# A change to a kernel

A Trainium2 kernel in raw Bass. Each change is traced through the code before it is run; then its result is given, and at the end why.

## The inputs

From the reference program:

~~~python
kernel_name = 'mk_prb_d1_jaxref_r4_321df6'
_drawn_inputs = setup_inputs
def setup_inputs(seed: int=0):
    np.random.seed(seed)
    _w = jnp.asarray
    def _L0_attn_setup():
        import jax, jax.numpy as jnp
        import numpy as np
        NUM_HEADS = 16
        ROPE_BASE = 10000.0
        def _rotate_half(x):
            half = x.shape[-1] // 2
            x1, x2 = (x[..., :half], x[..., half:])
            return jnp.concatenate((-x2, x1), axis=-1)
        def _rope_cos_sin(seq_len, dim, dtype):
            inv_freq = 1.0 / ROPE_BASE ** (jnp.arange(0, dim, 2, dtype=jnp.float32) / dim)
            t = jnp.arange(seq_len, dtype=jnp.float32)
            freqs = jnp.einsum('i,j->ij', t, inv_freq)
            emb = jnp.concatenate((freqs, freqs), axis=-1)
            return (emb.astype(dtype), None)
        key = jax.random.key(seed)
        k1, k2, k3 = jax.random.split(key, 3)
        B, S, D = (4, 256, 512)
        return {'hidden_states': jax.random.normal(k1, (B, S, D), dtype=jnp.float32), 'w_qkv': jax.random.normal(k2, (3 * D, D), dtype=jnp.float32) * 0.02, 'b_qkv': jax.random.normal(k3, (3 * D,), dtype=jnp.float32) * 0.02}
    _L0_attn_in = _L0_attn_setup()
    def _L0_ffn_setup():
        import jax, jax.numpy as jnp
        import numpy as np
        GROUP_SIZE = 64
        def ternary_quant(w_fp32, g=GROUP_SIZE):
            w = w_fp32.astype(jnp.bfloat16)
            w_g = w.reshape(-1, g)
            scale = jnp.clip(jnp.mean(jnp.abs(w_g), axis=-1, keepdims=True), 1e-08, None)
            q = jnp.clip(jnp.round(w_g / scale), -1, 1)
            w_hat = (q * scale).reshape(w.shape)
            return w + jax.lax.stop_gradient(w_hat - w)
        def rms_norm(x):
            eps = jnp.finfo(x.dtype).eps.astype(jnp.float32)
            xf = x.astype(jnp.float32)
            inv = jax.lax.rsqrt(jnp.mean(xf * xf, axis=-1, keepdims=True) + eps)
            return (xf * inv).astype(x.dtype)
        key = jax.random.key(seed)
        k1, k2, k3 = jax.random.split(key, 3)
        B, S, D = (2, 512, 512)
        H = 4 * D
        x = jax.random.normal(k1, (B, S, D), dtype=jnp.float32).astype(jnp.bfloat16)
        w_gate_up = jax.random.normal(k2, (2 * H, D), dtype=jnp.float32) * 0.02
        w_proj = jax.random.normal(k3, (D, H), dtype=jnp.float32) * 0.02
        return {'x': x, 'w_gate_up': w_gate_up, 'w_proj': w_proj}
    _L0_ffn_in = _L0_ffn_setup()
    _d = {'L0_attn_hidden_states': _L0_attn_in['hidden_states'], 'L0_attn_w_qkv': _L0_attn_in['w_qkv'], 'L0_attn_b_qkv': _L0_attn_in['b_qkv'], 'L0_ffn_w_gate_up': _L0_ffn_in['w_gate_up'], 'L0_ffn_w_proj': _L0_ffn_in['w_proj']}
    _x0 = _d['L0_attn_hidden_states']
    _d['L0_attn_hidden_states'] = jax.random.normal(jax.random.fold_in(jax.random.key(seed), 1), (1, 4096, 512), dtype=_x0.dtype)
    del _x0
    return _d
def setup_inputs(seed=0):
    import zlib
    import numpy as np
    out = dict(_drawn_inputs(seed))
    spreads = {}
    factors = {'L0_attn_w_qkv': 2.983, 'L0_attn_b_qkv': 3.284}
    for name, (base, spread) in spreads.items():
        noise = np.random.default_rng([zlib.crc32(name.encode()), seed]).standard_normal(out[name].shape)
        drawn = base * np.exp(spread * noise) if base else spread * noise
        out[name] = jnp.asarray(drawn.astype(out[name].dtype))
    for name, factor in factors.items():
        out[name] = (out[name] * factor).astype(out[name].dtype)
    return out
~~~

## The kernel

This version passes the check below. Parts that the changes do not touch are left out, as marked.

~~~python
import itertools
from contextlib import ExitStack
import numpy as np
import concourse.bass as bass
from concourse import mybir
ALU = mybir.AluOpType
ACT = mybir.ActivationFunctionType
AX = mybir.AxisListType
F32 = mybir.dt.float32
F32R = mybir.dt.float32r
BF16 = mybir.dt.bfloat16
P = 128
T = 4096
D = 512
HEADS = 16
HD = D // HEADS
HID = 4 * D
G = 512
NG = T // G
TPG = G // P
NT = T // P
KT = D // P
HT = HID // P
QKT = 2 * D // P
QUANT = 2 * HID * KT * P // P + HT * D
QC = QUANT // G
QPG = QC // NG
QGROUP = 64
GU_COLS = 2 * HT * KT * P
DMA = 16
MASKED = -1.0e30
SCALE = 1.0 / float(np.sqrt(np.float32(HD)))
LN_EPS = 1e-5
RMS_EPS = float(np.finfo(np.float32).eps)
ROT = [(i + HD // 2) % HD for i in range(HD)]
def declare(nc):
    dram = lambda name, shape, dt: nc.dram_tensor(name, shape, dt, kind="Internal").ap()
    return dict(
        xn=dram("xn_split", [NG, 2, P, KT, G], F32),
        wt=dram("w_ternary", [NG, P, QPG * G], F32),
        qk=dram("qk_split", [2, 2, HEADS // 8, 2, P, T], F32),
        v=dram("v_tokens", [NT, P, D], F32),
        y=dram("y_heads", [HEADS, P, NT, HD], F32),
    )
class Own:
    def __init__(self, eng, sem, start=0):
        self.eng, self.sem, self.start, self.n = eng, sem, start, 0
    def step(self, ins):
        self.later(ins)
        self.wait()
    def later(self, ins):
        self.n += 1
        ins.then_inc(self.sem, 1)
    def wait(self):
        self.eng.wait_ge(self.sem, self.start + self.n)
def constants(nc, ctx, K):
# ... lines 57 to 63 stand in the diff
    K["ones_hd"] = sb("ones_hd", [P, HD], F32)
    K["const_step"] = ctx.enter_context(nc.semaphore("const_step"))
    K["const_ready"] = ctx.enter_context(nc.semaphore("const_ready"))
# ... lines 67 to 79 stand in the diff
            own.step(pool.memset(K["block1"][0:QGROUP, 0:QGROUP], 1.0))
            own.step(pool.memset(K["block1"][QGROUP:P, QGROUP:P], 1.0))
# ... lines 82 to 92 stand in the diff
                                            compare_op=ALU.not_equal, fill=1.0, base=-HD * a,
                                            pattern=[[-1, HD]], channel_multiplier=1))
def project(nc, K, S, x, w_qkv, b_qk, b_v, rope, w_mlp):
    cols = QPG * G
    SLOTS = TPG + QKT
    CHUNKS = NG * QPG
    PJ = 4
    EB = 4
    WB = 4
    HALVES = 2
    KPH = QPG // HALVES
    BROWS = 33
    BIAS = 16 * DMA
    LAST = NG * SLOTS + 5
    STATS, MEAN, ROOT, APPLY, TURN, HIGH, LOW = 10, 9, 7, 5, 3, 2, 2
    assert KT * 3 * D == 2 * cols
    chunk_at = {15 * n // 8: n for n in range(CHUNKS)}
    def started(u):
        return None if u < 0 else chunk_at.get(u)
    def tile_of(u):
        return (u // SLOTS, u % SLOTS) if 0 <= u < NG * SLOTS else (None, None)
    def rows_of(u):
        g, s = tile_of(u)
        return (g, s - TPG) if g is not None and s >= TPG else (None, None)
    def next_group(u, lead):
        g, s = divmod(u + lead, SLOTS)
        return g if s == 0 and 0 < g < NG else None
    ctx = ExitStack()
    with ctx:
        sb = lambda name, shape, dt: ctx.enter_context(nc.sbuf_tensor(name, shape, dt))
        ps = lambda name, shape, dt: ctx.enter_context(nc.psum_tensor(name, shape, dt))
        sem = lambda name: ctx.enter_context(nc.semaphore(name))
        w_hi = sb("w_hi", [P, KT, 3 * D], F32R)
        w_lo = sb("w_lo", [P, KT, 3 * D], F32R)
        xg = [sb(f"xg{b}", [P, TPG, D], F32) for b in range(2)]
        stats = sb("stats", [P, TPG, 6], F32)
        mv = sb("mv", [P, TPG, 2], F32)
        ve = sb("ve", [P, TPG], F32)
        sd = sb("sd", [P, TPG], F32)
        r1 = sb("r1", [P, TPG], F32)
        r2 = sb("r2", [P, TPG], F32)
        r3 = sb("r3", [P, TPG], F32)
        r4 = sb("r4", [P, TPG], F32)
        rstd = sb("rstd", [P, TPG], F32)
        nmr = sb("nmr", [P, TPG], F32)
        x_hi = [sb(f"x_hi{b}", [P, KT, G], F32R) for b in range(2)]
        x_lo = [sb(f"x_lo{b}", [P, KT, G], F32R) for b in range(2)]
        bqk = sb("bqk", [P, QKT], F32)
        bv = sb("bv", [BROWS, D], F32)
        bvr = sb("bvr", [BROWS, D], F32R)
        bvh = sb("bvh", [BROWS, D], F32R)
        ones_r = sb("ones_r", [BROWS, P], F32R)
        cs = [sb(f"cs{b}", [P, 2, G], F32) for b in range(2)]
        vt = [sb(f"vt{t}", [P, D], F32) for t in range(TPG)]
        cross = [sb(f"cross{b}", [P, G], F32) for b in range(2)]
        er = [sb(f"er{b}", [P, G], F32) for b in range(EB)]
        e_hi = [sb(f"e_hi{b}", [P, G], F32R) for b in range(EB)]
        e_lo = [sb(f"e_lo{b}", [P, G], F32R) for b in range(EB)]
        wq = [sb(f"wq{b}", [P, cols], F32) for b in range(2)]
        wqo = sb("wqo", [P, cols], F32R)
        wb = [sb(f"wb{b}", [P, G], BF16) for b in range(WB)]
        wa = [sb(f"wa{b}", [P, G], BF16) for b in range(WB)]
        wg = [sb(f"wg{b}", [P, G], BF16) for b in range(WB)]
        wm = [sb(f"wm{b}", [P, G], BF16) for b in range(2)]
        wo = [sb(f"wo{b}", [P, G], BF16) for b in range(WB)]
        wc = sb("wc", [P, G], BF16)
        wk = sb("wk", [P, G], BF16)
        wks = sb("wks", [P, G], BF16)
        wh = sb("wh", [P, G], BF16)
        tr = [ps(f"tr{b}", [P, KT, P], F32) for b in range(2)]
        pj = [ps(f"pj{b}", [P, G], F32) for b in range(PJ)]
        qs = [ps(f"qs{b}", [P, G], F32) for b in range(2)]
        wv_loaded = sem("wv_loaded")
        wqk_loaded = [sem(f"wqk_loaded{k}") for k in range(KT)]
        w_hi_ready, w_split = sem("w_hi_ready"), sem("w_split")
        bias_loaded, bv_loaded = sem("bias_loaded"), sem("bv_loaded")
        bvr_set, bvh_ready, bvr_ready = sem("bvr_set"), sem("bvh_ready"), sem("bvr_ready")
        x_loaded = [sem(f"x_loaded{b}") for b in range(2)]
        cs_loaded = [sem(f"cs_loaded{b}") for b in range(2)]
        wq_loaded = [sem(f"wq_loaded{b}") for b in range(2)]
# ... lines 173 to 198 left out
        def _(sp):
# ... lines 200 to 226 left out
            for ab in range(2):
                for c in range(2):
                    for hh in range(4):
                        to, frm = 64 * c + 16 * hh, 32 * hh + 16 * (hh % 2 ^ ab)
                        sp.dma_start(bqk[to:to + 16, ab:QKT:2], b_qk[frm:frm + 16, c:QKT:2],
# ... lines 232 to 270 left out
        def _(dve):
            own = Own(dve, dve_step)
            def norm_stats(g):
                b = g % 2
                dve.wait_ge(x_loaded[b], DMA * (g // 2 + 1))
                for t in range(TPG):
                    last = dve.bn_stats(stats[:, t, :], xg[b][:, t, :])
                own.later(last)
            def norm_mean(g):
                own.wait()
                dve.sem_inc(gate, 1)
                for t in range(TPG):
                    last = dve.bn_aggr(mv[:, t, :], stats[:, t, :])
                own.step(last)
                if g >= 1:
                    dve.wait_ge(sd_ready, g)
                dve.tensor_scalar(ve[:, :], mv[:, :, 1], LN_EPS, None, ALU.add).then_inc(var_ready, 1)
            def norm_root(g, step):
# ... lines 289 to 296 left out
                elif step == 2:
                    own.later(dve.scalar_tensor_tensor(out=r3[:, :], in0=r2[:, :], scalar=1.0, in1=sd[:, :],
                                                       op0=ALU.mult, op1=ALU.add))
# ... lines 300 to 313 left out
            def straight(g, e):
# ... lines 315 to 321 left out
                own.later(dve.scalar_tensor_tensor(out=er[e % EB][:, :], in0=pj[(TPG + e) % PJ][:, :],
                                                   scalar=bqk[:, e:e + 1], in1=cs[g % 2][:, 0, :],
                                                   op0=ALU.add, op1=ALU.mult))
            def crossed(g, e):
# ... lines 326 to 328 left out
                dve.scalar_tensor_tensor(out=cross[e % 2][:, :], in0=pj[(TPG + e) % PJ][:, :],
                                         scalar=bqk[:, e:e + 1], in1=cs[g % 2][:, 1, :],
                                         op0=ALU.add, op1=ALU.mult).then_inc(e_read, 1)
            def turned(g, e):
                own.wait()
                dve.wait_ge(e_read, QKT * g + (e | 1) + 1)
                dve.tensor_tensor(er[e % EB][:, :], er[e % EB][:, :], cross[1 - e % 2][:, :],
                                  ALU.subtract if e % 2 else ALU.add).then_inc(er_ready, 1)
# ... lines 337 to 344 left out
            def ternary(n, step):
# ... lines 346 to 360 left out
                else:
                    if n >= WB:
                        dve.wait_ge(wqo_ready, n - WB + 1)
                    dve.tensor_tensor(wo[j][:, :], wb[j][:, :], wks[:, :], ALU.add).then_inc(wo_ready, 1)
# ... lines 365 to 377 left out
            for k in range(KT):
                dve.wait_ge(w_hi_ready, k + 2)
                for ab in range(2):
                    last = dve.tensor_tensor(kept(w_lo, k, ab), halves(k, ab), kept(w_hi, k, ab).bitcast(F32),
                                             ALU.subtract)
                last.then_inc(w_split, 1)
# ... lines 384 to 439 left out
        def _(act):
# ... lines 441 to 445 left out
            def norm_apply(g, half):
                b = g % 2
                act.wait_ge(rstd_ready, g + 1)
                for t in (2 * half, 2 * half + 1):
                    last = act.activation(xg[b][:, t, :], xg[b][:, t, :], ACT.Identity, bias=nmr[:, t:t + 1],
                                          scale=rstd[:, t:t + 1])
                last.then_inc(xn_ready, 1)
# ... lines 453 to 497 left out
            for k in range(KT):
                act.wait_ge(wqk_loaded[k], DMA)
                for ab in range(2):
                    last = act.activation(kept(w_hi, k, ab), halves(k, ab), ACT.Copy)
                last.then_inc(w_hi_ready, 1)
# ... lines 503 to 536 left out
        def _(pe):
# ... lines 538 to 543 left out
            def transposes(g, t):
# ... lines 545 to 548 left out
                for k in range(KT):
                    last = pe.transpose(tr[t % 2][:, k, :], xg[g % 2][:, t, k * P:(k + 1) * P], K["ident"][:, :])
                last.then_inc(tr_ready, 1)
            def v_tile(g, t):
# ... lines 553 to 559 left out
                for k in range(KT):
# ... lines 561 to 563 left out
                    last = pe.matmul(out, x_lo[b][:, k, tok], w_hi[:, k, wv], start=False, stop=(k == KT - 1))
                last.then_inc(v_ready, 1)
            def rows(g, e):
# ... lines 567 to 569 left out
                for k in range(KT):
                    pe.matmul(out, half_rows(w_hi, k, e), x_hi[b][:, k, :], start=(k == 0), stop=False)
                    pe.matmul(out, half_rows(w_hi, k, e), x_lo[b][:, k, :], start=False, stop=False)
                    last = pe.matmul(out, half_rows(w_lo, k, e), x_hi[b][:, k, :], start=False, stop=(k == KT - 1))
                last.then_inc(e_ready, 1)
# ... lines 575 to 600 left out
def shared(nc, K):
    ctx = K["scope"] = ExitStack()
    K["cols"] = ctx.enter_context(nc.sbuf_tensor("cols", [P, GU_COLS], F32R))
    K["qk_loaded"] = [ctx.enter_context(nc.semaphore(f"qk_loaded{b}")) for b in range(2)]
    K["kst"] = [K["cols"][:, b * T:(b + 1) * T] for b in range(2)]
    K["qst"] = [K["cols"][:, (2 + b) * T:(3 + b) * T] for b in range(2)]
def load_half_rows(sp, K, S, h, i):
    b, ab, part = h % 2, i // 6, i % 3
    block = slice(HD // 2 * (h % 8), HD // 2 * (h % 8 + 1))
    if i % 6 < 3:
        rows, hl = ((0, 0), (1, 0), (2, 1))[part]
        dst, qk = K["qst"][b], 0
    else:
        rows, hl = ((0, 0), (1, 1), (2, 0))[part]
        dst, qk = K["kst"][b], 1
    to = slice(rows * HD + HD // 2 * ab, rows * HD + HD // 2 * (ab + 1))
    sp.dma_start(dst[to, :].bitcast(F32), S["qk"][qk, hl, h // 8, ab, block, :]).then_inc(K["qk_loaded"][b], DMA)
def mlp(nc, K, S, x):
    shared(nc, K)
    ctx = ExitStack()
    with ctx:
        sb = lambda name, shape, dt: ctx.enter_context(nc.sbuf_tensor(name, shape, dt))
        ps = lambda name, shape, dt: ctx.enter_context(nc.psum_tensor(name, shape, dt))
        sem = lambda name: ctx.enter_context(nc.semaphore(name))
# ... lines 625 to 700 left out
        def _(pe):
            pe.sem_inc(ss_ready, 1)
            def group(g, first):
                for j in range(HT):
                    for u in range(2):
# ... lines 706 to 715 left out
                        for k in range(KT):
                            w = gu_wt[:, at + k * P:at + (k + 1) * P]
                            pe.matmul(out, w, x_hi[:, k, :], start=(k == 0), stop=False)
                            last = pe.matmul(out, w, x_lo[:, k, :], start=False, stop=(k == KT - 1))
                        last.then_inc(gu_ready, 1)
                for t in range(TPG):
                    tok = slice(t * P, (t + 1) * P)
                    pe.wait_ge(y_ready, TPG * g + t + 1)
                    for j in range(HT):
# ... lines 725 to 731 left out
                        last = pe.matmul(pr[t % 2][:, :], h_lo[:, j, tok], w, start=False, stop=(j == HT - 1))
                    last.then_inc(pr_ready, 1)
                    if t == 0:
                        pe.wait_ge(sqa_step, HT * (g + 1) + 2)
                        for s in range(TPG):
                            last = pe.matmul(pss[:, s:s + 1], sqa[:, s * P:(s + 1) * P], K["ones_hd"][:, 0:1],
                                             start=True, stop=True)
                        last.then_inc(ss_ready, 1)
# ... lines 740 to 760 left out
        def _(pool):
            pool.sem_inc(sqa_step, 2)
            with pool.Fori(0, NG) as g:
                for j in range(HT):
# ... lines 765 to 769 left out
                    else:
                        pool.wait_ge(sqa_step, HT * g + j + 2)
                        pool.tensor_tensor(sqa[:, :], sqa[:, :], sq[j % 2][:, :], ALU.add).then_inc(sqa_step, 1)
        DVE_STEPS = 5
        @block.vector
        def _(dve):
# ... lines 776 to 778 left out
            with dve.Fori(0, NG) as g:
# ... lines 780 to 793 left out
                dve.tensor_scalar(ms[:, :], pss[:, :], 1.0 / HID, RMS_EPS, ALU.mult, ALU.add).then_inc(ms_ready, 1)
# ... lines 795 to 797 left out
                own.step(dve.scalar_tensor_tensor(out=r3[:, :], in0=r2[:, :], scalar=1.0, in1=sd[:, :],
                                                  op0=ALU.mult, op1=ALU.add))
# ... lines 800 to 802 left out
                for t in range(TPG):
                    dve.wait_ge(pr_ready, TPG * g + t + 1)
                    dve.wait_ge(y_stored[t % 2], (TPG // 2 * g + t // 2 + 1) * DMA)
                    dve.scalar_tensor_tensor(out=yt[t % 2][:, :], in0=pr[t % 2][:, :], scalar=inv[:, t:t + 1],
                                             in1=xr[:, t, :], op0=ALU.mult, op1=ALU.add).then_inc(y_ready, 1)
def attend(nc, K, S, out):
# ... lines 809 to 812 left out
    MAXES = TPG * QUADS
    LEAD = 16
    ROW_LEADS = (5, 4, 3)
    AHEAD = LEAD * TPG
    RING = 10
    GROUPS = 4
    BANKS = 3
    FOLD_LAG = 3
    ROWS = 3 * HD
    MROWS = 2
    LOADS = 12 * DMA
    PIECES = 8
    VT = NT // PIECES
    LOAD_AT = 5
    quads = [(h, k, g, q) for h in range(HEADS) for k, g in enumerate(ORDER) for q in range(g + 1)]
    chunks = [(h, k, g, t, c) for h in range(HEADS) for k, g in enumerate(ORDER) for t in range(TPG)
              for c in range(g + 1)]
    ends = {chunks.index((h, k, g, TPG - 1, g)): NG * h + k for h in range(HEADS) for k, g in enumerate(ORDER)}
    begins = [quads.index((h, k, g, 0)) for h in range(HEADS) for k, g in enumerate(ORDER)]
    def diagonal(n):
        return quads[n][3] == quads[n][2]
    def pooled(n):
        _, _, g, q = quads[n]
        return q < (g - 1 if g in SUMMED else g)
    values_by = [0]
    adds_by = [0]
    for n in range(RUN):
        values_by.append(values_by[-1] + (not diagonal(n)))
        adds_by.append(adds_by[-1] + pooled(n))
    copied_by = [0]
    for h in range(HEADS):
        for g in ORDER:
            copied_by.append(copied_by[-1] + (g > 0))
    def freed(n):
        kk = NG * quads[n][0] + quads[n][1]
        return 0 if pooled(n) else kk + 1
    def coming(n):
        return [p for p in range(AHEAD + TPG * n, AHEAD + TPG * (n + 1)) if p < len(chunks)]
    ended = {}
    for n in range(RUN):
        for p in coming(n):
            if p in ends:
                ended[n] = ends[p]
    ahead_groups = sum(at < AHEAD for at in ends)
    fold_after, turn_in = {}, {}
    for n in range(RUN - 1):
        if diagonal(n):
            at = max([n + FOLD_LAG] + [f + 2 for f in fold_after])
            if at + 2 < RUN:
                fold_after[at], turn_in[at + 1] = n, n
    tail = [n for n in range(RUN) if diagonal(n) and n not in fold_after.values()]
    def together(n):
        _, _, g, q = quads[n]
        if q == g or (q % 2 == 0 and q < g - 1):
            return []
        return [n - 1, n] if q % 2 else [n]
    def group(n):
        return NG * quads[n][0] + quads[n][1]
    def free(n):
        return n not in fold_after and n not in turn_in and n - 1 not in turn_in
    rows_at, limit = {}, RUN
    for n in sorted(ended, reverse=True):
        kk = ended[n]
        at = next(at for lead in ROW_LEADS for at in range(min(limit - 1, begins[kk] - lead), n + 2, -1) if free(at))
        rows_at[at], limit = kk, at
    ctx = ExitStack()
    with K["scope"], ctx:
        sb = lambda name, shape, dt: ctx.enter_context(nc.sbuf_tensor(name, shape, dt))
        ps = lambda name, shape, dt: ctx.enter_context(nc.psum_tensor(name, shape, dt))
        sem = lambda name: ctx.enter_context(nc.semaphore(name))
        kst, qst, qk_loaded = K["kst"], K["qst"], K["qk_loaded"]
        vh = [sb(f"vh{b}", [P, NT, HD], F32) for b in range(2)]
        yh = [sb(f"yh{b}", [P, NT, HD], F32) for b in range(2)]
        pt = [sb(f"p{b}", [P, TPG, G], F32) for b in range(RING)]
        pmax = [sb(f"pmax{b}", [P, TPG, NG], F32) for b in range(2)]
        gmax = [sb(f"gmax{b}", [P, TPG], F32) for b in range(GROUPS)]
        nm = [sb(f"nm{b}", [P, MROWS, TPG], F32R) for b in range(GROUPS)]
        acc = [sb(f"acc{b}", [P, 2, G], F32) for b in range(GROUPS)]
        ot = [sb(f"ot{b}", [P, G], F32) for b in range(GROUPS)]
# ... lines 892 to 904 stand in the diff
        mx_ready, mx_read = sem("mx_ready"), sem("mx_read")
        gmax_ready = sem("gmax_ready")
        nm_ready, nmt_ready, line_ready = sem("nm_ready"), sem("nmt_ready"), sem("line_ready")
        row_loaded = [sem(f"row_loaded{b}") for b in range(GROUPS)]
        st_ready, p_ready = sem("st_ready"), sem("p_ready")
        pv_done = sem("pv_done")
        sum_done = sem("sum_done")
        o_copied = sem("o_copied")
        fold_done = sem("fold_done")
        fold_read = sem("fold_read")
        folded_ready = sem("folded_ready")
        turn_done = sem("turn_done")
        out_ready = sem("out_ready")
        dve_step, pool_step = sem("a_dve_step"), sem("a_pool_step")
        pool_gate = sem("pool_gate")
        block = ctx.enter_context(nc.Block())
        def width(n, j):
            return slice(j * P if diagonal(n) else 0, G)
        @block.sync
        def _(sp):
            out_v = out.rearrange("(t p) (h d) -> h p t d", p=P, d=HD)
            def load_values(h, i):
                t = slice(i * VT, (i + 1) * VT)
                sp.dma_start(vh[h % 2][:, t, :], S["v"][t, :, h * HD:(h + 1) * HD].rearrange("n p d -> p n d")).then_inc(v_loaded[h % 2], DMA)
            def load_y(h):
                sp.dma_start(yh[h % 2][:, :, :], S["y"][h]).then_inc(y_loaded[h % 2], DMA)
            def store_out(h, i):
                t = slice(i * VT, (i + 1) * VT)
                sp.dma_start(out_v[h][:, t, :], yh[h % 2][:, t, :]).then_inc(out_stored[h % 2], DMA)
            def spread(kk):
                b, h, g = kk % GROUPS, kk // NG, ORDER[kk % NG]
                sp.wait_ge(line_ready, kk + 1)
                sp.dma_start(qst[h % 2][ROWS:ROWS + MROWS, g * G:(g + 1) * G].bitcast(F32),
                             lines[b][:, :].bitcast(F32)).then_inc(row_loaded[b], DMA)
            for i in range(PIECES):
                load_values(0, i)
            load_y(0)
            for kk in range(ahead_groups):
                spread(kk)
            for n in range(RUN):
                h, at = n // QUADS, n % QUADS
                if n in rows_at:
                    spread(rows_at[n])
                if LOAD_AT <= at < LOAD_AT + 12 and h + 1 < HEADS:
                    sp.wait_ge(p_ready, TPG * n)
                    if at == LOAD_AT and h >= 1:
                        sp.wait_ge(fold_done, NG * h)
                    load_half_rows(sp, K, S, h + 1, at - LOAD_AT)
                i = at - LOAD_AT - 12
                if 0 <= i < PIECES and h + 1 < HEADS:
                    sp.wait_ge(p_ready, TPG * n)
                    load_values(h + 1, i)
                i = at - LOAD_AT - 12 - PIECES
                if 0 <= i < PIECES and h >= 1:
                    sp.wait_ge(p_ready, TPG * n)
                    sp.wait_ge(out_ready, h)
                    store_out(h - 1, i)
                if at == QUADS - 1 and h + 1 < HEADS:
                    if h >= 1:
                        sp.wait_ge(out_stored[(h - 1) % 2], PIECES * DMA * ((h - 1) // 2 + 1))
                    load_y(h + 1)
            sp.wait_ge(out_ready, HEADS)
            for i in range(PIECES):
                store_out(HEADS - 1, i)
            for b in range(2):
                sp.wait_ge(out_stored[b], PIECES * HEADS // 2 * DMA)
        @block.tensor
        def _(pe):
            def max_chunk(p):
                h, _, g, t, kc = chunks[p]
                b = h % 2
                q = slice(g * G + t * P, g * G + (t + 1) * P)
                w = (t + 1) * P if kc == g else G
                if p % MAXES == 0:
# ... lines 979 to 990 stand in the diff
                             K["ident"][:, :]).then_inc(nmt_ready, 1)
            def scores(n, j):
                h, _, g, q = quads[n]
                m, b = TPG * n + j, h % 2
                if j == 0 and q == 0:
                    kk = group(n)
                    pe.wait_ge(row_loaded[kk % GROUPS], DMA * (kk // GROUPS + 1))
                if m >= BANKS:
                    pe.wait_ge(p_ready, m - BANKS + 1)
                kb, w, bank = TPG * q + j, width(n, j), st[m % BANKS]
                last = pe.matmul(bank[:, w], kst[b][0:ROWS + MROWS, kb * P:(kb + 1) * P],
                                 qst[b][0:ROWS + MROWS, g * G + w.start:(g + 1) * G], start=True, stop=q < g)
                if q == g:
                    last = pe.matmul(bank[:, w.start:w.start + P], K["identr"][:, :], K["mask_k"][:, :],
                                     start=False, stop=True)
                last.then_inc(st_ready, 1)
            def values(n):
                h, k, g, q = quads[n]
                pe.wait_ge(p_ready, TPG * (n + 1))
                if q == 0 and k == 0:
                    pe.wait_ge(v_loaded[h % 2], PIECES * DMA * (1 + h // 2))
                if q == 0 and copied_by[group(n)] > 0:
                    pe.wait_ge(o_copied, copied_by[group(n)])
                for j in range(TPG):
                    last = pe.matmul(pv[j * HD:(j + 1) * HD, :], vh[h % 2][:, TPG * q + j, :], pt[n % RING][:, j, :],
                                     start=(q == 0), stop=(q == g - 1), skip_group_check=True)
                last.then_inc(pv_done, 1)
            def fold_group(n):
                h, _, g, _ = quads[n]
                kk, p = group(n), pt[n % RING]
                pe.wait_ge(p_ready, TPG * (n + 1))
                if g > 0:
                    pe.wait_ge(o_copied, copied_by[kk + 1])
                    for t in range(TPG):
                        pe.matmul(num[t * HD:(t + 1) * HD, :], K["fold"][:, :], ot[kk % GROUPS][:, t * P:(t + 1) * P],
                                  start=True, stop=False, skip_group_check=True)
                for s in range(TPG + 1):
                    for c in range(TPG):
                        tile = slice(c * HD, (c + 1) * HD)
                        if s <= c:
                            j, t = s, c
                            last = pe.matmul(num[tile, :], vh[h % 2][:, TPG * g + j, :], p[:, j, t * P:(t + 1) * P],
                                             start=(g == 0 and j == 0), stop=(j == t), skip_group_check=True)
                        else:
                            j, t = s - c - 1, TPG - 1 - c
                            last = pe.matmul(den[tile, :], K["ones_hd"][:, :], p[:, j, t * P:(t + 1) * P],
                                             start=(j == 0), stop=(g == 0 and j == t), skip_group_check=True)
                if g in SUMMED:
                    for j in range(TPG):
                        for c in range(TPG):
                            t = TPG - 1 - c
                            pe.matmul(den[c * HD:(c + 1) * HD, :], K["ones_hd"][:, :],
                                      pt[(n - 1) % RING][:, j, t * P:(t + 1) * P], start=False, stop=False,
                                      skip_group_check=True)
                if g > 0:
                    pe.wait_ge(sum_done, adds_by[n])
                    for half in range(2):
                        for c in range(TPG):
                            t = TPG - 1 - c
                            last = pe.matmul(den[c * HD:(c + 1) * HD, :], K["ones_hd"][:, :],
                                             acc[kk % GROUPS][:, half, t * P:(t + 1) * P], start=False,
                                             stop=(half == 1), skip_group_check=True)
                last.then_inc(fold_done, 1)
            def turn_group(n):
                pe.wait_ge(folded_ready, group(n) + 1)
                for k in range(2):
                    last = pe.transpose(turned[:, k, :], folds[:, k * P:(k + 1) * P], K["ident"][:, :])
                last.then_inc(turn_done, 1)
            waiting = []
            for p in range(AHEAD):
                max_chunk(p)
                if p in ends:
                    waiting.append((p + BANKS + 1, ends[p]))
                if waiting and (p == waiting[0][0] or p == AHEAD - 1):
                    kk = waiting.pop(0)[1]
                    if kk >= 1:
                        pe.wait_ge(line_ready, kk)
                    turn_maxima(kk)
            assert not waiting
            pe.wait_ge(ones_set, 2)
# ... lines 1071 to 1075 left out
                for j in range(TPG):
                    if n + 1 < RUN:
                        scores(n + 1, j)
                    if j < len(ahead):
                        max_chunk(ahead[j])
                if n in rows_at:
                    pe.wait_ge(line_ready, rows_free)
                    if folds_free > 0:
                        pe.wait_ge(fold_read, folds_free)
                    turn_maxima(rows_at[n])
                    rows_free = rows_at[n] + 1
                if n in turn_in:
                    turn_group(turn_in[n])
                for m in together(n):
                    values(m)
                if n in fold_after:
                    pe.wait_ge(line_ready, rows_free)
                    if folds_free > 0:
                        pe.wait_ge(fold_read, folds_free)
                    fold_group(fold_after[n])
                    folds_free = group(fold_after[n]) + 1
            for n in tail:
                pe.wait_ge(fold_read, folds_free)
                fold_group(n)
                turn_group(n)
                folds_free = group(n) + 1
        @block.scalar
        def _(act):
            def lines_of(kk):
                b = kk % GROUPS
                act.wait_ge(nmt_ready, kk + 1)
                if kk >= GROUPS:
                    act.wait_ge(row_loaded[b], DMA * (kk // GROUPS))
                act.activation(lines[b][:, :], misc[0:MROWS * TPG, 0:P], ACT.Copy).then_inc(line_ready, 1)
            def exps(n, blocks):
                old = n - RING
                for j in blocks:
                    act.wait_ge(st_ready, TPG * n + j + 1)
                    if j == 0 and old >= 0:
                        if freed(old) > 0:
                            act.wait_ge(fold_done, freed(old))
                        else:
                            act.wait_ge(pv_done, values_by[old + 1])
                            act.wait_ge(sum_done, adds_by[old + 1])
                    w = width(n, j)
                    act.activation(pt[n % RING][:, j, w], st[(TPG * n + j) % BANKS][:, w], ACT.Exp,
                                   scale=SCALE).then_inc(p_ready, 1)
            def copy_products(n):
                kk = group(n)
                act.wait_ge(pv_done, values_by[n + 1])
                if kk >= GROUPS:
                    act.wait_ge(fold_done, kk - GROUPS + 1)
                act.activation(ot[kk % GROUPS][:, :], pv[:, :], ACT.Copy).then_inc(o_copied, 1)
            def unload_fold(n):
                kk = group(n)
                act.wait_ge(fold_done, kk + 1)
                if kk >= 1:
                    act.wait_ge(turn_done, kk)
                act.activation(folds[:, :], misc[:, 0:2 * P], ACT.Copy).then_inc(folded_ready, 1)
            for kk in range(ahead_groups):
                lines_of(kk)
            exps(0, range(TPG))
            for n in range(RUN):
                if n + 1 < RUN:
                    exps(n + 1, range(0, 2))
                if n in turn_in:
                    unload_fold(turn_in[n])
                if n >= 1 and diagonal(n) and quads[n][2] > 0:
                    copy_products(n - 1)
                if n + 1 < RUN:
                    exps(n + 1, range(2, TPG))
                if n in rows_at:
                    lines_of(rows_at[n])
            for n in tail:
                unload_fold(n)
        @block.vector
        def _(dve):
            own = Own(dve, dve_step)
            def max_chunk(p):
# ... lines 1155 to 1161 stand in the diff
                dve.wait_ge(mx_read, p + 1)
                if kk >= GROUPS:
                    dve.wait_ge(nm_ready, kk - GROUPS + 1)
                dve.tensor_reduce(gmax[kk % GROUPS][:, :], pmax[kk % 2][:, :, 0:g + 1], axis=AX.X, op=ALU.max,
                                  negate=True).then_inc(gmax_ready, 1)
            def add_output(n, step):
                h, k, g, _ = quads[n]
                kk = group(n)
                products, totals = (turned[:, s, :].rearrange("p (t d) -> p t d", d=HD) for s in range(2))
                if step == 0:
                    dve.wait_ge(turn_done, kk + 1)
                    own.later(dve.reciprocal(rec[:, :], totals[:, :, 0]))
                    return
                if step == 1:
                    own.wait()
                    if k == 0:
                        dve.wait_ge(y_loaded[h % 2], DMA * (h // 2 + 1))
                for t in (2 * step - 2, 2 * step - 1):
                    y = yh[h % 2][:, TPG * g + t, :]
                    last = dve.scalar_tensor_tensor(out=y, in0=products[:, t, :], scalar=rec[:, TPG - 1 - t:TPG - t],
                                                    in1=y, op0=ALU.mult, op1=ALU.add)
                if step == 2:
                    last.then_inc(fold_read, 1)
# ... lines 1185 to 1190 stand in the diff
                    group_max(p - 1)
            for n in range(RUN):
                ahead = coming(n)
                for j in range(TPG):
                    if j < len(ahead):
                        max_chunk(ahead[j])
                        if ahead[j] - 1 in ends:
                            group_max(ahead[j] - 1)
                    if j < 3 and n - 1 in turn_in:
                        add_output(turn_in[n - 1], j)
                if not ahead and len(chunks) - 1 in coming(n - 1):
                    group_max(len(chunks) - 1)
            for n in tail:
                for step in range(3):
# ... lines 1205 to 1210 stand in the diff
            own = Own(pool, pool_step)
            def add(out, a, b):
                own.step(pool.tensor_tensor(out, a, b, ALU.add))
            def negate(kk):
                parts, m = nm[kk % GROUPS], gmax[kk % GROUPS]
                pool.wait_ge(gmax_ready, kk + 1)
                if kk >= GROUPS:
                    pool.wait_ge(nmt_ready, kk - GROUPS + 1)
                pool.sem_inc(pool_gate, 1)
                own.step(pool.tensor_copy(parts[:, 0, :], m[:, :]))
                pool.tensor_tensor(parts[:, 1, :], m[:, :], parts[:, 0, :].bitcast(F32),
                                   ALU.subtract).then_inc(nm_ready, 1)
            for kk in range(ahead_groups):
                negate(kk)
            for n in range(RUN):
                if n - 1 in ended:
                    negate(ended[n - 1])
                if not pooled(n):
                    continue
                _, _, g, q = quads[n]
                kk = group(n)
                e, a = pt[n % RING], acc[kk % GROUPS]
                if q == 0:
                    pool.wait_ge(p_ready, TPG * n + 4)
                    if kk >= GROUPS:
                        pool.wait_ge(fold_done, kk - GROUPS + 1)
                    add(a[:, :, :], e[:, 0:2, :], e[:, 2:4, :])
                else:
                    pool.wait_ge(p_ready, TPG * n + 2)
                    add(a[:, :, :], a[:, :, :], e[:, 0:2, :])
                    pool.wait_ge(p_ready, TPG * n + 4)
                    add(a[:, :, :], a[:, :, :], e[:, 2:4, :])
                pool.sem_inc(sum_done, 1)
def _rope_tables():
    inv = (np.float32(1.0) / np.power(np.float32(10000.0), np.arange(0, HD, 2, dtype=np.float32) / np.float32(HD))).astype(np.float32)
    ang = np.arange(T, dtype=np.float32)[:, None] * inv[None, :]
    ang = np.concatenate([ang, ang], axis=1).astype(np.float32)
    sign = np.where(np.arange(HD) < HD // 2, -1.0, 1.0).astype(np.float32)
    both = np.stack([np.cos(ang), np.sin(ang) * sign], axis=0)
    rows = np.tile(both, (1, 1, P // HD))
    return np.ascontiguousarray(rows.reshape(2, NG, G, P).transpose(1, 3, 0, 2)).astype(np.float32)
def build(nc, x, w_qkv, b_qk, b_v, w_mlp, rope, out):
    S = declare(nc)
    K = {}
    xv = x.rearrange("(g t p) d -> g p t d", t=TPG, p=P)
    ctx = ExitStack()
    with ctx:
        constants(nc, ctx, K)
        project(nc, K, S, xv, w_qkv, b_qk, b_v, rope, w_mlp)
        mlp(nc, K, S, xv)
        attend(nc, K, S, out)
def kernel(L0_attn_hidden_states, L0_attn_w_qkv, L0_attn_b_qkv, L0_ffn_w_gate_up, L0_ffn_w_proj):
    import concourse.bacc as _bacc
    from concourse.bass_utils import run_bass_kernel_spmd as _run
    x = np.ascontiguousarray(np.asarray(L0_attn_hidden_states).reshape(T, D))
    w = np.asarray(L0_attn_w_qkv).reshape(HEADS, 3, HD, KT, P).transpose(4, 3, 1, 0, 2)
    w_qkv = np.ascontiguousarray(w.reshape(P, KT * 3 * D))
    b = np.asarray(L0_attn_b_qkv).reshape(HEADS, 3, HD).transpose(1, 0, 2)
    b_qk = np.ascontiguousarray(b[:2].reshape(QKT, P).T)
    b_v = np.ascontiguousarray(b[2].reshape(1, D))
    gu = np.asarray(L0_ffn_w_gate_up).reshape(2, HT, P, KT, P).transpose(4, 1, 0, 3, 2).reshape(P, GU_COLS)
    pr = np.asarray(L0_ffn_w_proj).reshape(D, HT, P).transpose(2, 1, 0).reshape(P, HT * D)
    w_mlp = np.concatenate([gu, pr], axis=1).reshape(P, NG, QPG * G).transpose(1, 0, 2)
    arrays = {"x": x, "w_qkv": w_qkv, "b_qk": b_qk, "b_v": b_v, "w_mlp": np.ascontiguousarray(w_mlp), "rope": _rope_tables()}
    nc = _bacc.Bacc("TRN2", target_bir_lowering=False, num_devices=1)
    args = [nc.dram_tensor(n, a.shape, mybir.dt.from_np(a.dtype), kind="ExternalInput").ap() for n, a in arrays.items()]
    out = nc.dram_tensor("out", (T, D), F32, kind="ExternalOutput").ap()
    build(nc, *args, out)
    r = _run(nc, [arrays], core_ids=[0])
    return r.results[0]["out"].reshape(1, T, D)
~~~

## The check

Each version is built for the chip and then run in the instruction-level simulator with its race detector on. The run must end, and the outputs must be finite and agree with the reference within bounds. A version can fail by a data race, a semaphore race, a deadlock, NaN or inf, wrong values, a read of memory that it has not written, or a refusal by the build. The simulator fills memory that was never written with NaN and refuses most reads of bytes that still belong to an earlier tile.

## Change 1, to the kernel above

~~~diff
--- before.py
+++ after.py
@@ -57,7 +57,6 @@
     sb = lambda name, shape, dt: ctx.enter_context(nc.sbuf_tensor(name, shape, dt))
     K["ident"] = sb("ident", [P, P], F32)
     K["identr"] = sb("identr", [P, P], F32R)
-    K["mask_q"] = sb("mask_q", [P, P], F32R)
     K["mask_k"] = sb("mask_k", [P, P], F32R)
     K["block1"] = sb("block1", [P, P], BF16)
     K["fold"] = sb("fold", [P, HD], F32)
@@ -67,13 +66,12 @@
     dblock = ExitStack()
     with dblock:
         draft = lambda name: dblock.enter_context(nc.sbuf_tensor(name, [P, P], F32))
-        upper, lower = draft("upper"), draft("lower")
+        lower = draft("lower")
         block = dblock.enter_context(nc.Block())
         @block.gpsimd
         def _(pool):
             own = Own(pool, K["const_step"])
             own.step(pool.memset(K["ident"][:, :], 0.0))
-            own.step(pool.memset(upper[:, :], 0.0))
             own.step(pool.memset(lower[:, :], 0.0))
             own.step(pool.memset(K["fold"][:, :], 0.0))
             own.step(pool.memset(K["block1"][:, :], 0.0))
@@ -82,11 +80,9 @@
             own.step(pool.memset(K["ones_hd"][:, :], 1.0))
             own.step(pool.affine_select(out=K["ident"][:, :], in_=K["ident"][:, :], compare_op=ALU.not_equal,
                                         fill=1.0, base=0, pattern=[[-1, P]], channel_multiplier=1))
-            own.step(pool.affine_select(out=upper[:, :], in_=upper[:, :], compare_op=ALU.is_ge,
-                                        fill=MASKED, base=0, pattern=[[-1, P]], channel_multiplier=1))
             own.step(pool.affine_select(out=lower[:, :], in_=lower[:, :], compare_op=ALU.is_ge,
                                         fill=MASKED, base=0, pattern=[[1, P]], channel_multiplier=-1))
-            for to, frm in ((K["identr"], K["ident"]), (K["mask_q"], upper), (K["mask_k"], lower)):
+            for to, frm in ((K["identr"], K["ident"]), (K["mask_k"], lower)):
                 own.step(pool.tensor_copy(to[:, :], frm[:, :]))
             for a in range(P // HD):
                 own.step(pool.affine_select(out=K["fold"][:, :], in_=K["fold"][:, :],
@@ -892,13 +888,15 @@
         lines = [sb(f"lines{b}", [MROWS * TPG, P], F32R) for b in range(GROUPS)]
         folds = sb("folds", [P, 2 * P], F32)
         rec = sb("rec", [P, TPG], F32)
+        masked = [sb(f"masked{t}", [P, G], F32) for t in range(TPG)]
+        mask_q = sb("mask_q", [P, G], F32)
         st = [ps(f"st{b}", [P, G], F32) for b in range(BANKS)]
         mx = [ps(f"mx{b}", [P, G], F32) for b in range(BANKS)]
         pv = ps("pv", [P, G], F32)
         misc = ps("misc", [P, G], F32)
         num, den = misc[:, 0:P], misc[:, P:2 * P]
         turned = misc[:, 2 * P:].rearrange("p (k n) -> p k n", k=2)
-        ones_set = sem("ones_set")
+        ones_set, mask_set = sem("ones_set"), sem("mask_set")
         v_loaded = [sem(f"v_loaded{b}") for b in range(2)]
         y_loaded = [sem(f"y_loaded{b}") for b in range(2)]
         out_stored = [sem(f"out_stored{b}") for b in range(2)]
@@ -979,12 +977,8 @@
                     pe.wait_ge(qk_loaded[b], LOADS * (1 + h // 2))
                 if p >= BANKS:
                     pe.wait_ge(mx_read, p - BANKS + 1)
-                last = pe.matmul(mx[p % BANKS][:, 0:w], qst[b][0:ROWS, q], kst[b][0:ROWS, kc * G:kc * G + w],
-                                 start=True, stop=kc < g)
-                if kc == g:
-                    last = pe.matmul(mx[p % BANKS][:, w - P:w], K["identr"][:, :], K["mask_q"][:, :],
-                                     start=False, stop=True)
-                last.then_inc(mx_ready, 1)
+                pe.matmul(mx[p % BANKS][:, 0:w], qst[b][0:ROWS, q], kst[b][0:ROWS, kc * G:kc * G + w],
+                          start=True, stop=True).then_inc(mx_ready, 1)
             def turn_maxima(kk):
                 pe.wait_ge(nm_ready, kk + 1)
                 pe.transpose(misc[0:MROWS * TPG, 0:P], nm[kk % GROUPS][:, :, :].rearrange("p r t -> p (r t)").bitcast(F32),
@@ -1155,7 +1149,13 @@
                 _, k, g, t, kc = chunks[p]
                 w = (t + 1) * P if kc == g else G
                 dve.wait_ge(mx_ready, p + 1)
-                dve.reduce_max(pmax[k % 2][:, t, kc:kc + 1], mx[p % BANKS][:, 0:w], axis=AX.X).then_inc(mx_read, 1)
+                if kc < g:
+                    dve.reduce_max(pmax[k % 2][:, t, kc:kc + 1], mx[p % BANKS][:, :], axis=AX.X).then_inc(mx_read, 1)
+                else:
+                    if p >= 2:
+                        dve.wait_ge(mx_read, p - 1)
+                    dve.tensor_tensor_reduce(masked[t][:, 0:w], mx[p % BANKS][:, 0:w], mask_q[:, G - w:G],
+                                             1.0, MASKED, ALU.add, ALU.max, pmax[k % 2][:, t, kc:kc + 1]).then_inc(mx_read, 1)
             def group_max(p):
                 kk = ends[p]
                 g = ORDER[kk % NG]
@@ -1185,6 +1185,7 @@
                     if k == NG - 1:
                         dve.wait_ge(fold_read, kk + 1)
                         dve.sem_inc(out_ready, 1)
+            dve.wait_ge(mask_set, 2)
             for p in range(AHEAD):
                 max_chunk(p)
                 if p - 1 in ends:
@@ -1205,6 +1206,11 @@
                     add_output(n, step)
         @block.gpsimd
         def _(pool):
+            pool.memset(mask_q[:, :], 0.0).then_inc(mask_set, 1)
+            pool.wait_ge(mask_set, 1)
+            pool.affine_select(out=mask_q[:, G - P:], in_=mask_q[:, G - P:], compare_op=ALU.is_ge, fill=MASKED, base=0,
+                               pattern=[[-1, P]], channel_multiplier=1).then_inc(mask_set, 1)
+            pool.wait_ge(mask_set, 2)
             for b in range(2):
                 pool.memset(kst[b][ROWS:ROWS + MROWS, :].bitcast(F32), 1.0).then_inc(ones_set, 1)
             pool.wait_ge(ones_set, 2)
~~~

### Trace

1. Hunk by hunk.
- Constants hunk 1 removes `K["mask_q"]`, a `[P, P]` F32R tensor.
- Constants hunks 2 and 3 remove the draft `upper`, its memset, its `affine_select`, and its entry in the copy loop.
- Attend allocation hunk adds `masked[0..3]` and `mask_q`, each `[P, G]` F32 in SBUF, and the semaphore `mask_set`.
- PE `max_chunk` loses the masking matmul. One matmul now carries `start=True, stop=True` and `then_inc(mx_ready, 1)`.
- DVE `max_chunk` splits. Chunks with `kc < g` keep `reduce_max`. Diagonal chunks wait on `mx_read`, then run `tensor_tensor_reduce` into `masked[t]` and `pmax`.
- The DVE prologue gains `dve.wait_ge(mask_set, 2)`.
- The Pool prologue gains a memset and an `affine_select` of `mask_q`, with waits.

2. Do any users of the removed names remain? `K["mask_q"]` was read only in the removed matmul of `max_chunk`. `upper` was read only by the removed select and copy. `K["identr"]` still has a reader and a writer: `scores` multiplies `K["identr"]` by `K["mask_k"]`, and the loop still copies `ident` and `lower`. The constant steps go through `Own`, which counts the steps it is given, so a memset, a select and a copy fewer shift its waits by themselves. The printed lines show no fixed number that depends on the removed steps.

3. Is there space? In bytes per partition during attend:
- `cols` 65536, `vh` 8192, `yh` 8192, `pt` 10 × 8192 = 81920.
- `acc` 16384, `ot` 8192, `lines` 2048, `folds` 1024.
- `pmax` 256, `gmax` 64, `nm` 128, `rec` 16.
- Constants: `ident`, `identr`, `mask_k` 1536, `block1` 256, `fold` and `ones_hd` 256.

The sum is 194000. The new tensors add 5 × 2048 = 10240, giving 204240. The Trainium skill's SBUF page gives about 208 KiB usable, which is 212992. About 8.5 KiB stays free, and padding of small tensors does not reach that.

PSUM is unchanged: three `st`, three `mx`, `pv` and `misc` make eight banks.

4. Who writes `mask_q` before its first read? Pool issues `pool.memset(mask_q[:, :], 0.0).then_inc(mask_set, 1)`, waits for 1, then the select on columns 384 to 511 increments to 2. The memset and the select touch the same partitions, and the wait orders them. DVE runs `dve.wait_ge(mask_set, 2)` before chunk 0, so every later read sees both writes.

Can `mask_set` be met by the wrong increment? The select is issued only after the value is 1, so 1 means the memset and 2 means the select. There is no other incrementer. Pool's first two instructions wait on nothing in this block, so DVE's wait ends.

5. Is the mask the right triangle? The select keeps a column where partition minus column is at least 0, and otherwise fills with -1e30. In `mx`, the partition is the query within tile `t`, since the stationary is `qst[..., q]`, and the free index is the key. A kept cell has key ≤ query.

The diagonal chunk covers keys `kc * G` to `kc * G + w` with `w = (t + 1) * P`, and the read is `mask_q[:, G - w:G]`.
- For t=0, w=128 and the slice is 384:512, all triangle.
- For t=2, w=384 and the slice is 128:512: 256 zero columns, then the triangle, over keys 256 to 383, which are the queries' own keys.
- For t=3, the slice is 0:512, with the triangle on keys 384 to 511.

The shapes agree at w on both inputs and on `masked[t][:, 0:w]`. The fill plus a score stays finite, and column 0 of each row is always kept in the triangle. The row maximum is a real score.

6. Does the reduction compute the same number? The call passes scale 1.0, initial value MASKED, `ALU.add`, `ALU.max`, and the accumulator `pmax[k % 2][:, t, kc:kc + 1]`. Adding 0.0 leaves a kept score exact. Starting the maximum at -1e30 changes nothing, because real scores are far above it. The accumulator has shape `[P, 1]`, F32, in SBUF.

The positional order of the call cannot be confirmed from the printed code, which nowhere else uses this instruction. The argument kinds read consistently as out, two inputs, scale, seed, two operators, accumulator.

7. Are the operands legal? DVE takes one PSUM input, `mx`, and one SBUF input, `mask_q`. The PSUM page forbids a second PSUM tensor input, and there is only one. All operands start at partition 0, so the mixed-quadrant hazard of the Vector page does not arise: it needs two SBUF tensor inputs in different quadrants. The outputs are F32 in SBUF.

8. Is the reuse of `masked[t]` ordered? The first trip of a tile has no earlier write. A tile's diagonal chunk recurs after one whole group. Even a group with g=0 has four chunks, t = 0 to 3, so the previous write of `masked[t]` is at chunk p-4 or earlier. The wait `dve.wait_ge(mx_read, p - 1)` shows that chunks 0 to p-2 have completed, which covers p-4. For p=0 and p=1 no wait runs; no earlier write of `masked` can exist there.

Can the wait deadlock? Before chunk p, DVE has issued p increments on `mx_read`, one per chunk. A threshold of p-1 is already in flight.

Can other increments meet it? Only DVE increments `mx_read`, in queue order, once per branch, so the count still identifies the chunk. Nothing else reads `masked`.

9. Is `pmax` safe? The buffer for group kk was last read by `group_max` of kk-2, on the same queue. Between the two lie all the chunks of group kk-1, at least four. The diagonal write waits for chunk p-2, which was issued after that read, and the Vector queue is strict FIFO. The reader `group_max(p)` waits on `mx_read` at p+1, the increment of the diagonal instruction itself, so the accumulator value has landed. The Vector page describes an accumulator output as a main instruction plus an accumulator read; the single `then_inc` belongs to the whole call, and the printed code shows no split.

10. Are the `mx` banks still guarded? PE writes bank p % 3 only after `mx_read >= p - BANKS + 1`. With p=3 that is 1, the completion of chunk 0, whether its reader was `reduce_max` or the new instruction. DVE reads after `mx_ready >= p + 1`, which now comes from the one matmul. That matmul carries `start=True`, so it overwrites columns 0 to w and leaves no stale accumulation. For `kc < g`, w equals G, so reading `mx[p % BANKS][:, :]` covers only written columns; the diagonal reads exactly 0:w.

11. Neighbours on Pool: the `kst` memsets and `ones_set` follow, unchanged in count, so PE's `pe.wait_ge(ones_set, 2)` still holds. Pool's later waits are only delayed. `mask_q` and `masked` may lie where the earlier phase's buffers lay. The end of that phase is left out; the printed Pool memset of `kst` and DVE's first writes depend on the same block boundary.

12. No fault was found. The riskiest new access is the write of `masked[t]` with its `pmax` accumulator; `dve.wait_ge(mx_read, p - 1)` and group_max's `dve.wait_ge(mx_read, p + 1)` close it. What remains open is whether the builder accepts the positional form of `tensor_tensor_reduce`. The forecast is that the check will be passed.

Verdict before the run: it passes the check (chance of passing: 84 in 100).

### Result

The version passed the check. It also gave the right result on a Trainium2 chip.

## Why change 1 passed

A near version failed with a data race:

~~~text
RaceCondition: Single-core race (core 0)
WRITE(masked) without proper synchronization with prior op WRITE(masked) which is DVE instruction #1114, but this WRITE is only synchronized with DVE instructions through #1112.
Prior Instruction I-33258 : DVE TENSOR_TENSOR_REDUCE_ADD_MAX wait:S[mx_ready]>=62 out=[dt.float32@masked_set:[[512, 128], [1, 128]], dt.float32@pmax0_set+1:[[32, 128], [1, 1]]] in=[dt.float32@mx1_set:[[512, 128], [1, 128]], dt.float32@mask_q_set+384:[[512, 128], [1, 128]], -1000000000000000000000000000000, 1] isa_opcode=174 verify=True op_name=TENSOR_TENSOR_REDUCE_ADD_MAX rd1_en=True subdim=0 shape=CustomDveShape.TTSS imm2=0.0 row=1 perf_max=0 stateful=False 
[cut]
~~~

From that version to this one:

~~~diff
--- before.py
+++ after.py
@@ -889,5 +889,5 @@
         folds = sb("folds", [P, 2 * P], F32)
         rec = sb("rec", [P, TPG], F32)
-        masked = sb("masked", [P, G], F32)
+        masked = [sb(f"masked{t}", [P, G], F32) for t in range(TPG)]
         mask_q = sb("mask_q", [P, G], F32)
         st = [ps(f"st{b}", [P, G], F32) for b in range(BANKS)]
@@ -1153,5 +1153,7 @@
                     dve.reduce_max(pmax[k % 2][:, t, kc:kc + 1], mx[p % BANKS][:, :], axis=AX.X).then_inc(mx_read, 1)
                 else:
-                    dve.tensor_tensor_reduce(masked[:, 0:w], mx[p % BANKS][:, 0:w], mask_q[:, G - w:G],
+                    if p >= 2:
+                        dve.wait_ge(mx_read, p - 1)
+                    dve.tensor_tensor_reduce(masked[t][:, 0:w], mx[p % BANKS][:, 0:w], mask_q[:, G - w:G],
                                              1.0, MASKED, ALU.add, ALU.max, pmax[k % 2][:, t, kc:kc + 1]).then_inc(mx_read, 1)
             def group_max(p):
~~~

The change could most easily have broken at the scratch output of `dve.tensor_tensor_reduce`: successive diagonal chunks overwrite it on one queue.

In the near version all tiles share `masked[:, 0:w]`, and the only wait in `max_chunk` before the write is `mx_ready` at p + 1. Through PE's `pe.wait_ge(mx_read, p - BANKS + 1)`, that orders chunks 0 to p-3 and no later ones. The message's prior op waits for `mx_ready>=62`, so p = 61. Its output `pmax0_set+1` and its input `mask_q_set+384` give t = 0, kc = 1, hence g = 1. The next diagonal chunk is then 63, ordered only through chunk 60. This fits "only synchronized with DVE instructions through #1112" against #1114, if `group_max(59)`, issued between chunks 60 and 61, is #1113. The second op is cut from the message, so chunk 63 is likely.

This version writes `masked[t][:, 0:w]`. The same t returns no sooner than four chunks later, and `dve.wait_ge(mx_read, p - 1)` shows that chunks 0 to p-2 are complete. By the count, the split buffers with the old PE chain already reach p-4, so the added wait is extra margin for `masked`; the split alone is not run.

The rule comes from the message: on the Vector engine, queue order alone does not order two writes of the same bytes. The Vector page says the like of a read after a write.

The trace in hindsight. The forecast was right. Step 8 decided it: reuse at p-4 against a wait that covers p-2.

Step 9 is false in "Between the two lie all the chunks of group kk-1, at least four". `group_max(p - 1)` is issued after `max_chunk(p)`, so the read for kk-2 follows the first chunk of kk-1, and at least three chunks lie between. Its conclusion survives, since chunk p-2 still comes after that read.

Step 4 is also false to the letter in "Pool's first two instructions wait on nothing in this block": the select waits for `mask_set` at 1, as the step itself says earlier. That increment comes from Pool's own memset, so DVE's wait still ends.

The 194000, 10240 and 204240 of step 3 recount correctly.

Step 6 left the positional call open. The run settles it: the build accepted it, and the values were right on the chip too. Step 11 leaned on a left-out block end; the pass shows no fault there.

To carry over. When an elementwise-plus-reduce adds a scratch output on one Vector queue, count how many instructions back its waits really reach, through the other engine's bank wait included, and compare that with the shortest distance at which the same scratch bytes are rewritten.
